# A change to a kernel

A Trainium2 kernel in raw Bass. Each change is traced through the code before it is run; then its result is given, and at the end why.

## The kernel

This version passes the check below. Parts that the changes do not touch are left out, as marked.

~~~python
from contextlib import ExitStack
import concourse.bass as bass
from concourse import mybir
F32 = mybir.dt.float32
F32R = mybir.dt.float32r
I32 = mybir.dt.int32
ALU = mybir.AluOpType
ACT = mybir.ActivationFunctionType
AX = mybir.AxisListType
P = 128
EPS = 1e-5
BLOCK = 64
RING = 3
FILLER = -3.0e38
TAKEN = 3.0e38
LN_SUMS, LN_STATS, LN_AGGR, LN_DONE = 2, 6, 10, 14
def post_ln_kernel(nc, x, up_q, up_scale, b_up, up_a, up_b, dn_q, dn_scale, b_down, dn_a, dn_b,
                   w_key, w_value, w_output, w_shift, gate, time_decay, time_first, ln_gamma,
                   ln_beta, gate_w, w1, b1, w2, b2, sw1, sb1, sw2, sb2, out):
    B, T, D = x.shape
    H = up_q.shape[0]
    R = up_a.shape[1]
    S = w_key.shape[0]
    E = gate_w.shape[1]
    DT, TT, HT = D // P, T // P, H // P
    SHT = sw1.shape[1] // P
    NU = E + SHT
    assert (D, T, S, E, w1.shape[2], B) == (256, 512, 64, 8, P, 4)
    with ExitStack() as ctx:
        def sb(name, shape, dt=F32):
            return ctx.enter_context(nc.sbuf_tensor(name, shape, dt))
        def pair(name, shape):
            return sb(name + "_hi", shape, F32R), sb(name + "_lo", shape, F32R)
        def sem(name):
            return ctx.enter_context(nc.semaphore(name))
        def f32(ap):
            return ap.bitcast(F32)
        bank = {n: ctx.enter_context(nc.psum_tensor(n, [P, 512], F32))
                for n in ("T0", "T1", "U0", "U1", "D0", "D1", "M0", "M1")}
        Tb = [bank["T0"], bank["T1"]]
        Ub = [bank["U0"], bank["U1"]]
        Db = [bank["D0"], bank["D1"]]
        Mb = [bank["M0"], bank["M1"]]
        def tok(banks, t):
            return banks[t // 2][:, (t % 2) * D:(t % 2 + 1) * D]
        ident = sb("ident", [P, P])
        up_hl = pair("up_w", [P, DT, H])
        dn_hl = pair("dn_w", [P, HT, D])
# ... lines 49 to 53 left out
        w2_hl = pair("w2_w", [P, E, D])
        sw1_hl = pair("sw1_w", [P, DT, SHT * P])
        sw2_hl = pair("sw2_w", [P, SHT, D])
        b2_hl = pair("b2_rows", [P, D])
        bup_c = sb("bup_c", [P, HT])
# ... lines 59 to 66 left out
        def view(buf, at, *shape):
            n = shape[0] * (shape[1] if len(shape) > 1 else 1) * (shape[2] if len(shape) > 2 else 1)
            ap = buf[:, at:at + n]
            if len(shape) == 2:
                return ap.rearrange("p (a b) -> p a b", a=shape[0])
            if len(shape) == 3:
                return ap.rearrange("p (a b c) -> p a b c", a=shape[0], b=shape[1])
            return ap
        w1r = view(stage_moe, 0, E, DT, P)
        w2r = view(stage_moe, E * D, E, D)
        GB = 4
# ... lines 78 to 84 left out
        x2 = view(stage_q, 0, TT, D)
        x1 = view(stage_q, TT * D, TT, D)
# ... lines 87 to 95 left out
        rbuf = [r_01[:, 0, :], r_01[:, 1, :], view(stage_lora, 2 * H, T)]
# ... lines 97 to 102 left out
        obuf = sb("obuf", [P, TT, D])
# ... lines 104 to 119 left out
        xin = sb("xin", [P, TT, D])
# ... lines 121 to 134 left out
        x3 = [x3_0, x1]
# ... lines 136 to 138 left out
        marked = sb("marked", [P, TT, 2 * E])
        chosen = sb("chosen", [P, TT, E])
        gexp = sb("gexp", [P, TT, E])
        gsum = sb("gsum", [P, TT])
        gates = sb("gates", [P, TT, E])
        gates_hi = sb("gates_hi", [P, TT, E], F32R)
        gAT_r = sb("gAT_r", [P, T], F32R)
        r_hi = [sb(f"r_hi{i}", [P, T], F32R) for i in range(RING)]
        r_lo = [sb(f"r_lo{i}", [P, T], F32R) for i in range(RING)]
        ysum = sb("ysum", [P, TT, D])
        stats = sb("stats", [P, TT, 6])
        mv = {n: sb(f"mv{n}", [P, TT, 2]) for n in range(1, 6)}
        veps = sb("veps", [P, TT])
        rstd = {n: sb(f"rstd{n}", [P, TT]) for n in range(1, 6)}
        ld_x = sem("ld_x")
        ld_up = sem("ld_up")
        ld_dn = sem("ld_dn")
        ld_l1 = sem("ld_l1")
        ld_bc = sem("ld_bc")
        ld_moe = sem("ld_moe")
        saved = sem("saved")
# ... lines 160 to 178 left out
        t_lo = {n: sem(f"lo_{n}") for n in t_ps}
        ln = {n: sem(f"ln{n}") for n in range(1, 6)}
# ... lines 181 to 192 left out
        hid_r = sem("hid_r")
        hid_hi = sem("hid_hi")
# ... lines 195 to 207 left out
        gT_sb = sem("gT_sb")
        g_bc = sem("g_bc")
        mhid_ps = sem("mhid_ps")
        mhid_r = sem("mhid_r")
# ... lines 212 to 215 left out
        LN_OF = {1: (attn_ps, Mb), 2: (ffn_ps, Db), 3: (shift_ps, Mb), 4: (out_ps, Mb),
                 5: (moe_ps, Db)}
        N_GATE, N_SOFT, N_KV = 21, 5, 3
        L0 = [("x_split",), ("xT",), ("energy",), ("softmax",), ("PT",), ("attn",),
              ("ln_stats", 1), ("ln_apply", 1), ("x1T",)]
        L1 = [("x2T",), ("shift",), ("ln_stats", 3), ("ln_apply", 3), ("zT",), ("kv",), ("wkv",),
              ("outp",), ("ln_stats", 4), ("ln_apply", 4), ("x3T",), ("logits",), ("gating",),
              ("gT",)]
        def units(b, up, down, n, before=(), after=()):
            res = [(up, b, k) for k in range(LAG)] + list(before)
            for k in range(n):
                res += ([(up, b, k + LAG)] if k + LAG < n else []) + [(down, b, k)]
            return res
        LAG = 2
        def dense(f, m):
            res = units(f, "up", "down", HT) if f is not None else []
            if m is not None:
                rest = units(m, "eup", "edown", NU, before=[("gbias", m)])
                if f is not None:
                    res = res[:-2] + [rest[0], res[-2], rest[1], res[-1], ("ln_stats", f, 2), ("ln_apply", f, 2)]
                    rest = rest[LAG:]
                res += rest + [("ln_stats", m, 5), ("ln_apply", m, 5)]
            else:
                res += [("ln_stats", f, 2), ("ln_apply", f, 2)]
            return res
        def of(b, steps):
            return [(s[0], b, *s[1:]) for s in steps]
        def woven(main, side, at):
            res = []
            for i, s in enumerate(main):
                res.append(s)
                res += [side[n] for n, a in enumerate(at) if a == i]
            return res
        PLAN = {
            "start": [("x_split", 0), ("xT", 0), ("energy", 0), ("fold_up", 0), ("softmax", 0), ("PT", 0),
                      ("attn", 0), ("ln_stats", 0, 1), ("fold_down", 0), ("ln_apply", 0, 1), ("x1T", 0),
                      ("fold_l1", 0)],
            "first": [0, 1, 3, 4, 5, 7, 9, 11, 16],
            "L1": [0, 1, 2, 3, 4, 5, 6, 7, 8, 9, 10, 11, 12, 13],
            "L0": [20, 21, 24, 25, 27, 30, 32, 33, 39],
            "L1_last": [19, 20, 22, 23, 24, 26, 27, 29, 30, 31, 33, 34, 35, 37],
            "moe": 12,
        }
        PROLOGUE = PLAN["start"] + woven(dense(0, None), of(1, L0), PLAN["first"])
        PROLOGUE.insert(len(PLAN["start"]) + PLAN["moe"], ("fold_moe", 0))
        def middle(i):
            return woven(dense(i + 1, i), of(i, L1) + of(i + 2, L0), PLAN["L1"] + PLAN["L0"])
        LAST = (woven(dense(B - 1, B - 2), of(B - 2, L1) + of(B - 1, L1), PLAN["L1"] + PLAN["L1_last"])
                + dense(None, B - 1))
        def slot(b):
            return 1 if isinstance(b, int) and b == B - 1 else 0
        def run(eng, ops):
            for s in PROLOGUE:
                if s[0] in ops:
                    ops[s[0]](*s[1:])
            for i in range(B - 2):
                for s in middle(i):
                    if s[0] in ops:
                        ops[s[0]](*s[1:])
            for s in LAST:
                if s[0] in ops:
                    ops[s[0]](*s[1:])
        block = ctx.enter_context(nc.Block())
        @block.sync
        def _(sp):
            def load_x(b):
                sp.dma_start(xin[:], x[b].rearrange("(t p) d -> p t d", p=P)).then_inc(ld_x, 16)
            load_x(0)
            sp.dma_start(upq, up_q.rearrange("(k p) d -> p k d", p=P)).then_inc(ld_up, 16)
            sp.dma_start(ups[:], up_scale.rearrange("(k p) c -> p k c", p=P)).then_inc(ld_up, 16)
            sp.wait_ge(zeroed, 1)
            sp.dma_start(upa[:, :, 0:R], up_a.rearrange("(t p) r -> p t r", p=P)).then_inc(ld_up, 16)
            sp.dma_start(upb[0:R, :], up_b).then_inc(ld_up, 16)
            sp.dma_start(bup_c[:], b_up.rearrange("(k p) -> p k", p=P),
                         allow_slow_non_contiguous=True).then_inc(ld_up, 16)
            sp.dma_start(dnq, dn_q.rearrange("(t p) h -> p t h", p=P)).then_inc(ld_dn, 16)
            sp.dma_start(dns[:], dn_scale.rearrange("(t p) c -> p t c", p=P)).then_inc(ld_dn, 16)
            sp.dma_start(dna[:, :, 0:R], dn_a.rearrange("(k p) r -> p k r", p=P)).then_inc(ld_dn, 16)
            sp.dma_start(dnb[0:R, :], dn_b).then_inc(ld_dn, 16)
            sp.dma_start(w1r, w1.rearrange("e (t p) h -> p e t h", p=P)).then_inc(ld_moe, 16)
            sp.dma_start(w2r, w2.rearrange("e p d -> p e d")).then_inc(ld_moe, 16)
            sp.dma_start(sw1r, sw1.rearrange("(t p) h -> p t h", p=P)).then_inc(ld_moe, 16)
            sp.dma_start(sw2r, sw2.rearrange("(t p) d -> p t d", p=P)).then_inc(ld_moe, 16)
            sp.dma_start(b2r[1:1 + E, :], b2).then_inc(ld_moe, 16)
            sp.dma_start(b2r[1 + E:1 + 2 * E, :], b2).then_inc(ld_moe, 16)
            sp.dma_start(b2r[1 + 2 * E:2 + 2 * E, :], sb2.rearrange("(a d) -> a d", a=1)).then_inc(ld_moe, 16)
            sp.dma_start(b1_c[:, 0:E], b1.rearrange("e p -> p e"),
                         allow_slow_non_contiguous=True).then_inc(ld_moe, 16)
            sp.dma_start(b1_c[:, E:NU], sb1.rearrange("(k p) -> p k", p=P),
                         allow_slow_non_contiguous=True).then_inc(ld_moe, 16)
            sp.dma_start(gwr[:], gate_w.rearrange("(t p) e -> p t e", p=P)).then_inc(ld_moe, 16)
            sp.wait_ge(ln[1], LN_SUMS)
            load_x(1)
            def save(b):
                sp.wait_ge(ln[5], b * LN_DONE + LN_DONE)
                sp.dma_start(out[b].rearrange("(t p) d -> p t d", p=P), obuf[:]).then_inc(saved, 16)
            for i in range(B - 2):
                sp.wait_ge(ln[1], (i + 1) * LN_DONE + LN_SUMS)
                sp.dma_start(xin[:], x.rearrange("b (t p) d -> b p t d", p=P)[bass.ds(i + 2, 1)].rearrange("a p t d -> (a p) t d")).then_inc(ld_x, 16)
                sp.wait_ge(ln[5], i * LN_DONE + LN_DONE)
                sp.dma_start(out.rearrange("b (t p) d -> b p t d", p=P)[bass.ds(i, 1)].rearrange("a p t d -> (a p) t d"), obuf[:]).then_inc(saved, 16)
            for b in (B - 2, B - 1):
                save(b)
            sp.wait_ge(saved, 16 * (B + 1))
        @block.gpsimd
        def _(pool):
            g = nc.gpsimd
            g.memset(ident[:], 0.0).then_inc(id_ready, 1)
            pool.wait_ge(id_ready, 1)
            g.affine_select(out=ident[:], in_=ident[:], compare_op=ALU.not_equal, fill=1.0, base=0,
                            pattern=[[-1, P]], channel_multiplier=1).then_inc(id_ready, 1)
            for zero in (upa, upb, dna, dnb, b2r[:]):
# ... lines 328 to 331 left out
            def x_split(b):
                pool.wait_ge(ld_x, b * 16 + 16)
                if not (isinstance(b, int) and b < 2):
                    pool.wait_ge(shift_ps, (b - 2) * 2 + 2)
                g.tensor_copy(x_hl[0][:], xin[:]).then_inc(x_parts, 1)
                pool.wait_ge(x_parts, b * 2 + 1)
                g.tensor_tensor(x_hl[1][:], xin[:], f32(x_hl[0][:]), ALU.subtract).then_inc(x_parts, 1)
            def ln_stats(b, n):
                if n == 1:
                    pool.wait_ge(const_ready, 3)
                pool.wait_ge(ln[n], b * LN_DONE + LN_AGGR)
                g.tensor_scalar(veps[:], mv[n][:, :, 1], EPS, None, ALU.add).then_inc(ln_eps[n], 1)
                pool.wait_ge(ln_eps[n], b + 1)
                g.tensor_tensor(rstd[n][:], veps[:], mhalf[:], ALU.pow).then_inc(ln_r[n], 1)
            def bias_row(b):
                pool.wait_ge(ld_bc, 16 * 5)
                if isinstance(b, int) and b == 0:
                    pool.wait_ge(dn_lo, 4)
                else:
                    pool.wait_ge(ln[2], (b - 1) * LN_DONE + LN_SUMS)
                pool.wait_ge(ln[1], b * LN_DONE + LN_DONE)
                for t in range(TT):
                    op = g.tensor_tensor(x1res[:, t, :], x1[:, t, :], bdown_bc[:], ALU.add)
                    op.then_inc(res1, 1)
            def keep_row(b):
                pool.wait_ge(fold_a, 3)
                pool.wait_ge(fold_v, 8)
                pool.wait_ge(ln[2], b * LN_DONE + LN_DONE)
                for t in range(TT):
                    g.tensor_tensor(x2keep[:, t, :], x2[:, t, :], keep_bc[:], ALU.mult).then_inc(keep2, 1)
            def fold_moe(_):
                pool.wait_ge(ld_moe, 16 * 10)
                parts = [(gw_hl, gwr), (b2_hl, b2r), (w1_hl, w1r), (w2_hl, w2r), (sw1_hl, sw1r),
                         (sw2_hl, sw2r)]
                for n, (hl, raw) in enumerate(parts):
                    g.tensor_copy(hl[0][:], raw[:]).then_inc(wsplit, 1)
                    pool.wait_ge(wsplit, 2 * n + 1)
                    g.tensor_tensor(hl[1][:], raw[:], f32(hl[0][:]), ALU.subtract).then_inc(wsplit, 1)
            def fold_l1(_):
                pool.wait_ge(l1_ps, 2)
                g.memset(gA[:], 0.0).then_inc(const_ready, 1)
                pool.wait_ge(const_ready, 4)
                g.memset(gA[:, :, 1 + 2 * E:2 + 2 * E], 1.0).then_inc(const_ready, 1)
                g.memset(gB[:], 0.0).then_inc(const_ready, 1)
            def gT(b):
                pool.wait_ge(gT_sb, b * 3 + 1)
                for e in range(GB):
                    g.drain()
                    g.partition_broadcast(gbc[:, e, :], gAT[32 * e:32 * e + 1, :],
                                          channels=P).then_inc(g_bc, 1)
                g.drain()
            def eup(b, k):
                if k + GB < E:
                    pool.wait_ge(gT_sb, b * 3 + 2)
                    pool.wait_ge(mhid_g, b * E + k + 1)
                    g.drain()
                    g.partition_broadcast(gbc[:, k, :], gBT[32 * k:32 * k + 1, :],
                                          channels=P).then_inc(g_bc, 1)
                    g.drain()
            def ln_apply(b, n):
                if n == 1:
                    bias_row(b)
                if n == 2:
                    keep_row(b)
# ... lines 396 to 398 left out
        def _(act):
            a = nc.scalar
            for dst, src in ((bdown_bc, b_down), (gate_bc, gate), (gamma_bc, ln_gamma),
                             (beta_bc, ln_beta)):
                act.dma_start(dst[:], src.rearrange("(a d) -> a d", a=1).to_broadcast((P, D))).then_inc(ld_bc, 16)
            act.dma_start(gate_c[:, 0:DT], gate.rearrange("(t p) -> p t", p=P),
                          allow_slow_non_contiguous=True).then_inc(ld_bc, 16)
# ... lines 406 to 412 left out
            def turned(name, hl, b):
                for t in range(DT):
                    act.wait_ge(t_ps[name], b * DT + t + 1)
                    a.activation(hl[0][:, t, :], Tb[t][:], ACT.Copy).then_inc(t_hi[name], 1)
            def softmax(b):
                act.wait_ge(soft_v, b * N_SOFT + 2)
                for i in range(DT):
                    a.activation(prob[:, i, :], Mb[0][:, i * D:(i + 1) * D], ACT.Exp, bias=nmx[:, i:i + 1],
                                 accum_out=esum[:, i:i + 1]).then_inc(soft_e, 1)
            def PT(b):
                act.wait_ge(PT_ps, b + 1)
                a.activation(PT_hl[0][:].rearrange("p t d -> p (t d)"), Mb[1][:], ACT.Copy).then_inc(PT_hi, 1)
            def fold_up(_):
                act.wait_ge(lora_t, 1)
                a.activation(upaT[:], Db[1][:, 0:D], ACT.Copy).then_inc(lora_sb, 1)
                for i in range(2):
                    act.wait_ge(lora_t, 2 + i)
                    a.activation(dnaT[:, i * 512:(i + 1) * 512], Ub[i][:], ACT.Copy).then_inc(lora_sb, 1)
                for n in range(4):
                    act.wait_ge(up_ps, n + 1)
                    a.activation(up_hl[0][:, n // 2, (n % 2) * 512:(n % 2 + 1) * 512], (Db + Ub)[n][:],
                                 ACT.Copy).then_inc(up_hi, 1)
            def fold_down(_):
                for n in range(4):
                    act.wait_ge(dn_ps, n + 1)
                    a.activation(dn_hl[0][:, 2 * n:2 * n + 2, :].rearrange("p k d -> p (k d)"),
                                 (Db + Ub)[n][:], ACT.Copy).then_inc(dn_hi, 1)
                act.wait_ge(ld_bc, 16 * 5)
                a.activation(gate_bc[:], gate_bc[:], ACT.Tanh, scale=0.5).then_inc(fold_a, 1)
                a.activation(gate_c[:, DT:2 * DT], gate_c[:, 0:DT], ACT.Tanh, scale=0.5).then_inc(fold_a, 1)
                act.wait_ge(ld_l1, 16 * 7)
                a.activation(tdec[:, 1:2], tdec[:, 0:1], ACT.Exp).then_inc(fold_a, 1)
            def fold_l1(_):
                act.wait_ge(l1_ps, 1)
                a.activation(sh_hl[0][:].rearrange("p t d -> p (t d)"), Mb[0][:], ACT.Copy).then_inc(l1_hi, 1)
                act.wait_ge(l1_ps, 2)
                a.activation(kv_hl[0][:].rearrange("p t d -> p (t d)"), Mb[1][:, 0:D], ACT.Copy).then_inc(l1_hi, 1)
                a.activation(wo_hl[0][:], Mb[1][:, D:2 * D], ACT.Copy).then_inc(l1_hi, 1)
            def up(b, k):
                act.wait_ge(hid_ps, b * HT + k + 1)
                a.activation(rbuf[k % RING], Ub[k % 2][:], ACT.Relu, bias=bup_c[:, k:k + 1]).then_inc(hid_r, 1)
                act.wait_ge(hid_r, b * HT + k + 1)
                a.activation(r_hi[k % RING][:], rbuf[k % RING], ACT.Copy).then_inc(hid_hi, 1)
            def kv(b):
                act.wait_ge(kv_ps, b + 1)
                a.activation(tanh_k[S:2 * S, :], Mb[0][S:2 * S, :], ACT.Tanh, bias=kvc[S:2 * S, 1:2],
                             scale=0.5).then_inc(kv_act, 1)
                act.wait_ge(kv_act, b * 2 + 1)
                a.activation(ex_k[0:S, :], tanh_k[S:2 * S, :], ACT.Exp, bias=kvc[S:2 * S, 2:3],
                             scale=kvc[S:2 * S, 2:3]).then_inc(kv_act, 1)
            def states_hi(b):
                act.wait_ge(kv_v, b * N_KV + 2)
                a.activation(st_hl[0:S, :], states[0:S, :], ACT.Copy).then_inc(st_hi, 1)
            def gating(b):
                act.wait_ge(gate_v, b * N_GATE + 11)
                a.activation(gexp[:], gexp[:], ACT.Exp).then_inc(gate_e, 1)
            def gT(b):
                act.wait_ge(gT_ps, b * 2 + 1)
                a.activation(gAT, Tb[0][:], ACT.Copy).then_inc(gT_sb, 1)
                act.wait_ge(gT_ps, b * 2 + 2)
                a.activation(gBT, Tb[1][:], ACT.Copy).then_inc(gT_sb, 1)
                a.activation(gAT_r[:], Tb[0][:], ACT.Copy).then_inc(gT_sb, 1)
            def eup(b, k):
                r = (HT + k) % RING
                act.wait_ge(mhid_ps, b * NU + k + 1)
                a.activation(rbuf[r], Ub[k % 2][:], ACT.Gelu, bias=b1_c[:, k:k + 1]).then_inc(mhid_r, 1)
                if k < E:
                    act.wait_ge(mhid_g, b * E + k + 1)
                else:
                    act.wait_ge(mhid_r, b * NU + k + 1)
                a.activation(r_hi[r][:], rbuf[r], ACT.Copy).then_inc(mhid_hi, 1)
            run(act, {
                "xT": lambda b: turned("xT", xT_hl, b), "x1T": lambda b: turned("x1T", x1T_hl, b),
                "x2T": lambda b: turned("x2T", x2T_hl, b), "zT": lambda b: turned("zT", zT_hl, b),
                "x3T": lambda b: turned("x3T", x3T_hl[slot(b)], b), "softmax": softmax, "PT": PT,
# ... lines 488 to 490 left out
        def _(dve):
            v = nc.vector
            v.memset(pad[:], 0.0).then_inc(saved, 16)
            v.memset(decay[:], 1.0).then_inc(const_ready, 1)
            def turned(name, hl, b):
                for t in range(DT):
                    dve.wait_ge(t_hi[name], b * DT + t + 1)
                    v.tensor_tensor(hl[1][:, t, :], Tb[t][:], f32(hl[0][:, t, :]), ALU.subtract).then_inc(t_lo[name], 1)
            def ln_stats(b, n):
                ready, banks = LN_OF[n]
                res = {1: xin, 2: x1res, 3: x2keep, 4: x2, 5: x3[slot(b)]}[n]
                base = b * LN_DONE
                if n == 2:
                    dve.wait_ge(res1, b * TT + TT)
                if n == 3:
                    dve.wait_ge(keep2, b * TT + TT)
                for i in range(2):
                    dve.wait_ge(ready, b * 2 + i + 1)
                    v.tensor_tensor(ysum[:, 2 * i:2 * i + 2, :].rearrange("p t d -> p (t d)"), banks[i][:],
                                    res[:, 2 * i:2 * i + 2, :].rearrange("p t d -> p (t d)"),
                                    ALU.add).then_inc(ln[n], 1)
                for t in range(TT):
                    dve.wait_ge(ln[n], base + t // 2 + 1 if t < 2 else base + LN_SUMS + t - 2 + (0 if t == 2 else 0))
                    v.bn_stats(stats[:, t, :], ysum[:, t, :]).then_inc(ln[n], 1)
                for t in range(TT):
                    dve.wait_ge(ln[n], base + LN_SUMS + TT)
                    v.bn_aggr(mv[n][:, t, :], stats[:, t, :]).then_inc(ln[n], 1)
            def ln_apply(b, n):
                dst = {1: x1, 2: x2, 3: z, 4: x3[slot(b)], 5: obuf}[n]
                if n == 5:
                    dve.wait_ge(saved, b * 16 + 16)
                dve.wait_ge(ln_r[n], b + 1)
                for t in range(TT):
                    v.tensor_scalar(dst[:, t, :], ysum[:, t, :], mv[n][:, t, 0:1], rstd[n][:, t:t + 1],
                                    ALU.subtract, ALU.mult).then_inc(ln[n], 1)
            def softmax(b):
                base = b * N_SOFT
                dve.wait_ge(energy_ps, b + 1)
                v.tensor_reduce(mx[:], Mb[0][:].rearrange("p (i j) -> p i j", i=DT), AX.X, ALU.max).then_inc(soft_v, 1)
                dve.wait_ge(soft_v, base + 1)
                v.tensor_scalar(nmx[:], mx[:], -1.0, None, ALU.mult).then_inc(soft_v, 1)
                dve.wait_ge(soft_e, b * DT + DT)
                v.reciprocal(erec[:], esum[:]).then_inc(soft_v, 1)
                dve.wait_ge(soft_v, base + 3)
                for i in range(DT):
                    v.tensor_scalar(prob[:, i, :], prob[:, i, :], erec[:, i:i + 1], None, ALU.mult).then_inc(soft_v, 1)
            def PT(b):
                dve.wait_ge(PT_hi, b + 1)
                v.tensor_tensor(PT_hl[1][:].rearrange("p t d -> p (t d)"), Mb[1][:],
                                f32(PT_hl[0][:]).rearrange("p t d -> p (t d)"), ALU.subtract).then_inc(PT_lo, 1)
            def dequant(dst, q, scale, n):
                v.scalar_tensor_tensor(
                    out=dst.rearrange("p k (c j) -> p (k c) j", j=BLOCK),
                    in0=q.rearrange("p k (c j) -> p (k c) j", j=BLOCK), scalar=-7.5,
                    in1=scale[:].rearrange("p k (c a) -> p (k c) a", a=1).to_broadcast((P, n, BLOCK)),
                    op0=ALU.add, op1=ALU.mult).then_inc(fold_v, 1)
            def fold_up(_):
                dve.wait_ge(ld_up, 16 * 5)
                dequant(wq, upq, ups, HT * D // BLOCK)
                for n in range(4):
                    dst = (slice(None), n // 2, slice((n % 2) * 512, (n % 2 + 1) * 512))
                    dve.wait_ge(up_hi, n + 1)
                    v.tensor_tensor(up_hl[1][dst], (Db + Ub)[n][:], f32(up_hl[0][dst]), ALU.subtract).then_inc(up_lo, 1)
            def fold_down(_):
                dve.wait_ge(ld_dn, 16 * 4)
# ... lines 556 to 566 left out
                for t in range(DT):
                    v.tensor_scalar(shr[:, t, :], shr[:, t, :], gate_c[:, t:t + 1], None, ALU.mult).then_inc(fold_v, 1)
                v.tensor_tensor(kvb, kvr[:], beta_bc[:], ALU.mult).then_inc(fold_v, 1)
                v.tensor_tensor(kvr[:], kvr[:], gamma_bc[:], ALU.mult).then_inc(fold_v, 1)
                dve.wait_ge(fold_v, 8)
                v.tensor_reduce(kvc[:, 0:1], kvb, AX.X, ALU.add).then_inc(fold_v, 1)
                dve.wait_ge(fold_v, 9)
                v.tensor_scalar(kvc[:, 1:2], kvc[:, 0:1], 0.5, None, ALU.mult).then_inc(fold_v, 1)
                dve.wait_ge(fold_a, 3)
                v.tensor_scalar(kvc[:, 2:3], tdec[:, 1:2], -0.5, None, ALU.mult).then_inc(fold_v, 1)
                dve.wait_ge(const_ready, 3)
                v.tensor_scalar(decay[0:S, :], decay[0:S, :], tdec[0:S, 1:2], None, ALU.mult).then_inc(fold_v, 1)
            def fold_l1(_):
                dve.wait_ge(l1_hi, 1)
                v.tensor_tensor(sh_hl[1][:].rearrange("p t d -> p (t d)"), Mb[0][:],
                                f32(sh_hl[0][:]).rearrange("p t d -> p (t d)"), ALU.subtract).then_inc(l1_lo, 1)
                dve.wait_ge(l1_hi, 3)
                v.tensor_tensor(kv_hl[1][:].rearrange("p t d -> p (t d)"), Mb[1][:, 0:D],
                                f32(kv_hl[0][:]).rearrange("p t d -> p (t d)"), ALU.subtract).then_inc(l1_lo, 1)
                v.tensor_tensor(wo_hl[1][:], Mb[1][:, D:2 * D], f32(wo_hl[0][:]), ALU.subtract).then_inc(l1_lo, 1)
            def up(b, k):
                dve.wait_ge(hid_hi, b * HT + k + 1)
                r = k % RING
                v.tensor_tensor(r_lo[r][:], rbuf[r], f32(r_hi[r][:]), ALU.subtract).then_inc(hid_lo, 1)
            def recur(b):
                dve.wait_ge(kv_act, b * 2 + 2)
                if isinstance(b, int) and b == 0 or True:
                    dve.wait_ge(fold_v, 12)
                v.scalar_tensor_tensor(out=wkv[0:S, :], in0=Mb[0][0:S, :], scalar=kvc[0:S, 0:1],
                                       in1=ex_k[0:S, :], op0=ALU.add, op1=ALU.mult).then_inc(kv_v, 1)
                dve.wait_ge(kv_v, b * N_KV + 1)
                v.tensor_tensor_scan(states[0:S, :], decay[0:S, :], wkv[0:S, :], 0.0, ALU.mult, ALU.add).then_inc(kv_v, 1)
                dve.wait_ge(st_hi, b + 1)
                v.tensor_tensor(st_hl[S:2 * S, :], states[0:S, :], f32(st_hl[0:S, :]), ALU.subtract).then_inc(kv_v, 1)
            def gating(b):
                base, n = b * N_GATE, [0]
                def step(op):
                    op.then_inc(gate_v, 1)
                    n[0] += 1
                def settle():
                    dve.wait_ge(gate_v, base + n[0])
                dve.wait_ge(logit_ps, b + 1)
                dve.wait_ge(const_ready, 6)
# ... lines 610 to 631 left out
                step(v.tensor_copy(gates_hi[:], gates[:]))
                step(v.tensor_copy(gA[:].rearrange("p t (j c) -> p t j c", c=32)[:, :, :, 0], gates[:, :, 0:4]))
                step(v.tensor_copy(gB[:].rearrange("p t (j c) -> p t j c", c=32)[:, :, :, 0], gates[:, :, 4:8]))
                settle()
                step(v.tensor_copy(gA[:, :, 1:1 + E], f32(gates_hi[:])))
                step(v.tensor_tensor(gA[:, :, 1 + E:1 + 2 * E], gates[:], f32(gates_hi[:]), ALU.subtract))
                while n[0] < N_GATE:
                    step(v.memset(pad[:], 0.0))
            def eup(b, k):
                r = (HT + k) % RING
                if k < E:
                    dve.wait_ge(mhid_r, b * NU + k + 1)
                    dve.wait_ge(g_bc, b * E + k + 1)
                    v.tensor_tensor(rbuf[r], rbuf[r], gbc[:, k % GB, :], ALU.mult).then_inc(mhid_g, 1)
                dve.wait_ge(mhid_hi, b * NU + k + 1)
                v.tensor_tensor(r_lo[r][:], rbuf[r], f32(r_hi[r][:]), ALU.subtract).then_inc(mhid_lo, 1)
            run(dve, {
                "xT": lambda b: turned("xT", xT_hl, b), "x1T": lambda b: turned("x1T", x1T_hl, b),
                "x2T": lambda b: turned("x2T", x2T_hl, b), "zT": lambda b: turned("zT", zT_hl, b),
                "x3T": lambda b: turned("x3T", x3T_hl[slot(b)], b), "softmax": softmax, "PT": PT,
                "ln_stats": ln_stats, "ln_apply": ln_apply, "fold_up": fold_up, "fold_down": fold_down,
                "fold_l1": fold_l1, "up": up, "wkv": recur, "gating": gating, "eup": eup})
        @block.tensor
        def _(pe):
            mm = nc.tensor.matmul
            def three(dst, w_hl, m_hl, cols, rows, first, last):
                for i, (w, m) in enumerate(((0, 0), (0, 1), (1, 0))):
                    op = mm(dst, w_hl[w][cols], m_hl[m][rows], start=first and i == 0,
                            stop=last and i == 2, skip_group_check=True)
                return op
            def turn(src, name, after, b, count):
                for t in range(DT):
                    for c in range(TT):
                        if t == 0:
                            pe.wait_ge(after, b * count + count - TT + c + 1)
                        op = nc.tensor.transpose(Tb[t][:, c * P:(c + 1) * P], src[:, c, t * P:(t + 1) * P], ident[:])
                    op.then_inc(t_ps[name], 1)
            def xT(b):
                pe.wait_ge(id_ready, 2)
                pe.wait_ge(ld_x, b * 16 + 16)
                for t in range(DT):
                    for c in range(TT):
                        op = nc.tensor.transpose(Tb[t][:, c * P:(c + 1) * P], xin[:, c, t * P:(t + 1) * P], ident[:])
                    op.then_inc(t_ps["xT"], 1)
            def energy(b):
                pe.wait_ge(x_parts, b * 2 + 2)
                for i in range(DT):
                    for c in range(TT):
                        op = three(Mb[0][:, i * D:(i + 1) * D], x_hl, x_hl, (slice(None), c, slice(i * P, (i + 1) * P)),
                                   (slice(None), c, slice(None)), c == 0, c == TT - 1)
                op.then_inc(energy_ps, 1)
            def PT(b):
                pe.wait_ge(soft_v, b * N_SOFT + 5)
                for j in range(DT):
                    for i in range(DT):
                        op = nc.tensor.transpose(Mb[1][:, j * D + i * P:j * D + (i + 1) * P],
                                                 prob[:, i, j * P:(j + 1) * P], ident[:])
                op.then_inc(PT_ps, 1)
            def attn(b):
                pe.wait_ge(PT_lo, b + 1)
                pe.wait_ge(t_lo["xT"], b * DT + DT)
                for c in range(TT):
                    for j in range(DT):
                        op = three(tok(Mb, c), xT_hl, PT_hl, (slice(None), j, slice(c * P, (c + 1) * P)),
                                   (slice(None), j, slice(None)), j == 0, j == DT - 1)
                    if c % 2:
                        op.then_inc(attn_ps, 1)
# ... lines 699 to 733 left out
            def fold_l1(_):
                pe.wait_ge(ln[1], LN_SUMS)
                pe.wait_ge(fold_v, 8)
                for t in range(DT):
# ... lines 738 to 745 left out
                op.then_inc(l1_ps, 1)
            def x1T(b):
                turn(x1, "x1T", ln[1], b, LN_DONE)
            def up(b, k):
                if k == 0:
                    pe.wait_ge(dn_lo, 4)
                    pe.wait_ge(t_lo["x1T"], b * DT + DT)
                if k >= 2:
                    pe.wait_ge(hid_r, b * HT + k - 1)
                for t in range(DT):
                    op = three(Ub[k % 2][:], up_hl, x1T_hl, (slice(None), t, slice(k * P, (k + 1) * P)),
                               (slice(None), t, slice(None)), t == 0, t == DT - 1)
                op.then_inc(hid_ps, 1)
            def down_of(k, r, hl, first, last):
                for c in range(TT):
                    op = three(tok(Db, c), (r_hi[r], r_lo[r]), hl, (slice(None), slice(c * P, (c + 1) * P)),
                               (slice(None), k if hl is not sw2_hl else k - E, slice(None)), first and c % 2 == 0, last)
                    if last and c % 2:
                        op.then_inc(moe_ps if hl is not dn_hl else ffn_ps, 1)
            def down(b, k):
                pe.wait_ge(hid_lo, b * HT + k + 1)
                down_of(k, k % RING, dn_hl, k == 0, k == HT - 1)
            def x2T(b):
                turn(x2, "x2T", ln[2], b, LN_DONE)
            def shift(b):
                pe.wait_ge(l1_lo, 3)
                pe.wait_ge(t_lo["x2T"], b * DT + DT)
                for c in range(TT):
                    s = (c + TT // 2) % TT
                    for t in range(DT):
                        op = three(tok(Mb, c), x2T_hl, sh_hl, (slice(None), t, slice(s * P, (s + 1) * P)),
                                   (slice(None), t, slice(None)), t == 0, t == DT - 1)
                    if c % 2:
                        op.then_inc(shift_ps, 1)
            def zT(b):
                turn(z, "zT", ln[3], b, LN_DONE)
            def kv(b):
                pe.wait_ge(t_lo["zT"], b * DT + DT)
                for t in range(DT):
                    op = three(Mb[0][:], kv_hl, zT_hl, (slice(None), t, slice(None)), (slice(None), t, slice(None)),
                               t == 0, t == DT - 1)
                op.then_inc(kv_ps, 1)
            def outp(b):
                pe.wait_ge(kv_v, b * N_KV + 3)
                for c in range(TT):
                    for n in range(2):
                        op = mm(tok(Mb, c), st_hl[:, c * P:(c + 1) * P], wo_hl[n][:], start=n == 0, stop=n == 1,
                                skip_group_check=True)
                    if c % 2:
                        op.then_inc(out_ps, 1)
            def x3T(b):
                turn(x3[slot(b)], "x3T", ln[4], b, LN_DONE)
            def logits(b):
                pe.wait_ge(wsplit, 12)
                pe.wait_ge(t_lo["x3T"], b * DT + DT)
                for c in range(TT):
                    for t in range(DT):
                        op = three(Mb[1][:, c * E:(c + 1) * E], x3T_hl[slot(b)], gw_hl,
                                   (slice(None), t, slice(c * P, (c + 1) * P)), (slice(None), t, slice(None)),
                                   t == 0, t == DT - 1)
                op.then_inc(logit_ps, 1)
            def gT(b):
                pe.wait_ge(gate_v, b * N_GATE + N_GATE)
                for n, src in enumerate((gA, gB)):
                    for c in range(TT):
                        op = nc.tensor.transpose(Tb[n][:, c * P:(c + 1) * P], src[:, c, :], ident[:])
                    op.then_inc(gT_ps, 1)
            def eup(b, k):
                if k == 0:
                    pe.wait_ge(wsplit, 12)
                if k >= 2:
                    pe.wait_ge(mhid_r, b * NU + k - 1)
                elif not (isinstance(b, int) and b == B - 1):
                    pe.wait_ge(hid_r, (b + 1) * HT + HT - 1 + k)
                w, cols = (w1_hl, (slice(None), k)) if k < E else (sw1_hl, (slice(None),))
                for t in range(DT):
                    at = (*cols, t, slice(None)) if k < E else (slice(None), t, slice((k - E) * P, (k - E + 1) * P))
                    op = three(Ub[k % 2][:], w, x3T_hl[slot(b)], at, (slice(None), t, slice(None)), t == 0, t == DT - 1)
                op.then_inc(mhid_ps, 1)
            def gbias(b):
                pe.wait_ge(gT_sb, b * 3 + 3)
                pe.wait_ge(ln[2], (b + 1) * LN_DONE + LN_SUMS) if not (isinstance(b, int) and b == B - 1) else \
                    pe.wait_ge(ln[5], (b - 1) * LN_DONE + LN_SUMS)
                for c in range(TT):
                    for n in range(2):
                        mm(tok(Db, c), gAT_r[:, c * P:(c + 1) * P], b2_hl[n][:], start=n == 0 and c % 2 == 0, stop=False,
                           skip_group_check=True)
            def edown(b, k):
                pe.wait_ge(mhid_lo, b * NU + k + 1)
                down_of(k, (HT + k) % RING, w2_hl if k < E else sw2_hl, False, k == NU - 1)
            run(pe, {"xT": xT, "energy": energy, "PT": PT, "attn": attn, "fold_up": fold_up, "fold_down": fold_down,
                     "fold_l1": fold_l1, "x1T": x1T, "up": up, "down": down, "x2T": x2T, "shift": shift, "zT": zT,
                     "kv": kv, "outp": outp, "x3T": x3T, "logits": logits, "gT": gT, "eup": eup, "gbias": gbias,
                     "edown": edown})
_INS = ["L0_attn_x", "L0_ffn_w_up_q", "L0_ffn_w_up_scale", "L0_ffn_b_up", "L0_ffn_w_up_lora_a",
        "L0_ffn_w_up_lora_b", "L0_ffn_w_down_q", "L0_ffn_w_down_scale", "L0_ffn_b_down",
        "L0_ffn_w_down_lora_a", "L0_ffn_w_down_lora_b", "L1_attn_W_key", "L1_attn_W_value",
        "L1_attn_W_output", "L1_attn_W_shift", "L1_attn_gate", "L1_attn_time_decay",
        "L1_attn_time_first", "L1_attn_ln_gamma", "L1_attn_ln_beta", "L1_ffn_gate_w", "L1_ffn_w1",
        "L1_ffn_b1", "L1_ffn_w2", "L1_ffn_b2", "L1_ffn_shared_w1", "L1_ffn_shared_b1",
        "L1_ffn_shared_w2", "L1_ffn_shared_b2"]
def kernel(**inputs):
# ... lines 848 to 852 left out
    for name in _INS:
        a = np.ascontiguousarray(inputs[name])
        arrays[f"in_{name}"] = a
        args.append(nc.dram_tensor(f"in_{name}", a.shape, mybir.dt.from_np(a.dtype), kind="ExternalInput").ap())
    shape = inputs["L0_attn_x"].shape
    args.append(nc.dram_tensor("out_x", shape, F32, kind="ExternalOutput").ap())
# ... lines 859 to 862 left out
~~~

## The check

Each version is built for the chip and then run in the instruction-level simulator with its race detector on. The run must end, and the outputs must be finite and agree with the reference within bounds. A version can fail by a data race, a semaphore race, a deadlock, NaN or inf, wrong values, a read of memory that it has not written, or a refusal by the build. The simulator fills memory that was never written with NaN and refuses most reads of bytes that still belong to an earlier tile.

## Change 1, to the kernel above

~~~diff
--- before.py
+++ after.py
@@ -145,7 +145,6 @@
         gAT_r = sb("gAT_r", [P, T], F32R)
         r_hi = [sb(f"r_hi{i}", [P, T], F32R) for i in range(RING)]
         r_lo = [sb(f"r_lo{i}", [P, T], F32R) for i in range(RING)]
-        ysum = sb("ysum", [P, TT, D])
         stats = sb("stats", [P, TT, 6])
         mv = {n: sb(f"mv{n}", [P, TT, 2]) for n in range(1, 6)}
         veps = sb("veps", [P, TT])
@@ -227,16 +226,19 @@
                 res += ([(up, b, k + LAG)] if k + LAG < n else []) + [(down, b, k)]
             return res
         LAG = 2
-        def dense(f, m):
-            res = units(f, "up", "down", HT) if f is not None else []
+        def dense(m, f):
+            res = []
             if m is not None:
-                rest = units(m, "eup", "edown", NU, before=[("gbias", m)])
-                if f is not None:
-                    res = res[:-2] + [rest[0], res[-2], rest[1], res[-1], ("ln_stats", f, 2), ("ln_apply", f, 2)]
+                res = units(m, "eup", "edown", NU, before=[("gbias", m)])
+            if f is not None:
+                rest = units(f, "up", "down", HT)
+                if m is not None:
+                    res[-2:] = [rest[0], res[-2], rest[1], res[-1]]
                     rest = rest[LAG:]
-                res += rest + [("ln_stats", m, 5), ("ln_apply", m, 5)]
-            else:
-                res += [("ln_stats", f, 2), ("ln_apply", f, 2)]
+            if m is not None:
+                res += [("ln_stats", m, 5), ("ln_apply", m, 5)]
+            if f is not None:
+                res += rest + [("ln_stats", f, 2), ("ln_apply", f, 2)]
             return res
         def of(b, steps):
             return [(s[0], b, *s[1:]) for s in steps]
@@ -251,24 +253,25 @@
                       ("attn", 0), ("ln_stats", 0, 1), ("fold_down", 0), ("ln_apply", 0, 1), ("x1T", 0),
                       ("fold_l1", 0)],
             "first": [0, 1, 3, 4, 5, 7, 9, 11, 16],
-            "L1": [0, 1, 2, 3, 4, 5, 6, 7, 8, 9, 10, 11, 12, 13],
-            "L0": [20, 21, 24, 25, 27, 30, 32, 33, 39],
-            "L1_last": [19, 20, 22, 23, 24, 26, 27, 29, 30, 31, 33, 34, 35, 37],
+            "second": [0, 1, 2, 3, 4, 5, 6, 7, 9, 10, 11, 12, 14, 17],
+            "L0": [0, 1, 2, 4, 6, 8, 10, 11, 13],
+            "L1": [14, 15, 17, 18, 20, 24, 25, 27, 30, 31, 33, 34, 36, 38],
+            "last": [0, 1, 3, 4, 6, 7, 8, 10, 12, 13, 15, 16, 18, 20],
             "moe": 12,
         }
-        PROLOGUE = PLAN["start"] + woven(dense(0, None), of(1, L0), PLAN["first"])
+        PROLOGUE = PLAN["start"] + woven(dense(None, 0), of(1, L0), PLAN["first"])
         PROLOGUE.insert(len(PLAN["start"]) + PLAN["moe"], ("fold_moe", 0))
+        PROLOGUE += woven(dense(None, 1), of(0, L1), PLAN["second"])
         def middle(i):
-            return woven(dense(i + 1, i), of(i, L1) + of(i + 2, L0), PLAN["L1"] + PLAN["L0"])
-        LAST = (woven(dense(B - 1, B - 2), of(B - 2, L1) + of(B - 1, L1), PLAN["L1"] + PLAN["L1_last"])
-                + dense(None, B - 1))
+            return woven(dense(i - 1, i + 1), of(i + 1, L0) + of(i, L1), PLAN["L0"] + PLAN["L1"])
+        LAST = woven(dense(B - 2, None), of(B - 1, L1), PLAN["last"]) + dense(B - 1, None)
         def slot(b):
             return 1 if isinstance(b, int) and b == B - 1 else 0
         def run(eng, ops):
             for s in PROLOGUE:
                 if s[0] in ops:
                     ops[s[0]](*s[1:])
-            for i in range(B - 2):
+            for i in range(1, B - 1):
                 for s in middle(i):
                     if s[0] in ops:
                         ops[s[0]](*s[1:])
@@ -309,11 +312,11 @@
             def save(b):
                 sp.wait_ge(ln[5], b * LN_DONE + LN_DONE)
                 sp.dma_start(out[b].rearrange("(t p) d -> p t d", p=P), obuf[:]).then_inc(saved, 16)
-            for i in range(B - 2):
-                sp.wait_ge(ln[1], (i + 1) * LN_DONE + LN_SUMS)
-                sp.dma_start(xin[:], x.rearrange("b (t p) d -> b p t d", p=P)[bass.ds(i + 2, 1)].rearrange("a p t d -> (a p) t d")).then_inc(ld_x, 16)
-                sp.wait_ge(ln[5], i * LN_DONE + LN_DONE)
-                sp.dma_start(out.rearrange("b (t p) d -> b p t d", p=P)[bass.ds(i, 1)].rearrange("a p t d -> (a p) t d"), obuf[:]).then_inc(saved, 16)
+            for i in range(1, B - 1):
+                sp.wait_ge(ln[1], i * LN_DONE + LN_SUMS)
+                sp.dma_start(xin[:], x.rearrange("b (t p) d -> b p t d", p=P)[bass.ds(i + 1, 1)].rearrange("a p t d -> (a p) t d")).then_inc(ld_x, 16)
+                sp.wait_ge(ln[5], (i - 1) * LN_DONE + LN_DONE)
+                sp.dma_start(out.rearrange("b (t p) d -> b p t d", p=P)[bass.ds(i - 1, 1)].rearrange("a p t d -> (a p) t d"), obuf[:]).then_inc(saved, 16)
             for b in (B - 2, B - 1):
                 save(b)
             sp.wait_ge(saved, 16 * (B + 1))
@@ -450,9 +453,9 @@
                 a.activation(wo_hl[0][:], Mb[1][:, D:2 * D], ACT.Copy).then_inc(l1_hi, 1)
             def up(b, k):
                 act.wait_ge(hid_ps, b * HT + k + 1)
-                a.activation(rbuf[k % RING], Ub[k % 2][:], ACT.Relu, bias=bup_c[:, k:k + 1]).then_inc(hid_r, 1)
+                a.activation(rbuf[(NU + k) % RING], Ub[k % 2][:], ACT.Relu, bias=bup_c[:, k:k + 1]).then_inc(hid_r, 1)
                 act.wait_ge(hid_r, b * HT + k + 1)
-                a.activation(r_hi[k % RING][:], rbuf[k % RING], ACT.Copy).then_inc(hid_hi, 1)
+                a.activation(r_hi[(NU + k) % RING][:], rbuf[(NU + k) % RING], ACT.Copy).then_inc(hid_hi, 1)
             def kv(b):
                 act.wait_ge(kv_ps, b + 1)
                 a.activation(tanh_k[S:2 * S, :], Mb[0][S:2 * S, :], ACT.Tanh, bias=kvc[S:2 * S, 1:2],
@@ -473,7 +476,7 @@
                 a.activation(gBT, Tb[1][:], ACT.Copy).then_inc(gT_sb, 1)
                 a.activation(gAT_r[:], Tb[0][:], ACT.Copy).then_inc(gT_sb, 1)
             def eup(b, k):
-                r = (HT + k) % RING
+                r = k % RING
                 act.wait_ge(mhid_ps, b * NU + k + 1)
                 a.activation(rbuf[r], Ub[k % 2][:], ACT.Gelu, bias=b1_c[:, k:k + 1]).then_inc(mhid_r, 1)
                 if k < E:
@@ -498,30 +501,31 @@
                     v.tensor_tensor(hl[1][:, t, :], Tb[t][:], f32(hl[0][:, t, :]), ALU.subtract).then_inc(t_lo[name], 1)
             def ln_stats(b, n):
                 ready, banks = LN_OF[n]
+                y = {1: x1, 2: x2, 3: z, 4: x3[slot(b)], 5: obuf}[n]
                 res = {1: xin, 2: x1res, 3: x2keep, 4: x2, 5: x3[slot(b)]}[n]
                 base = b * LN_DONE
                 if n == 2:
                     dve.wait_ge(res1, b * TT + TT)
                 if n == 3:
                     dve.wait_ge(keep2, b * TT + TT)
+                if n == 5:
+                    dve.wait_ge(saved, b * 16 + 16)
                 for i in range(2):
                     dve.wait_ge(ready, b * 2 + i + 1)
-                    v.tensor_tensor(ysum[:, 2 * i:2 * i + 2, :].rearrange("p t d -> p (t d)"), banks[i][:],
+                    v.tensor_tensor(y[:, 2 * i:2 * i + 2, :].rearrange("p t d -> p (t d)"), banks[i][:],
                                     res[:, 2 * i:2 * i + 2, :].rearrange("p t d -> p (t d)"),
                                     ALU.add).then_inc(ln[n], 1)
                 for t in range(TT):
-                    dve.wait_ge(ln[n], base + t // 2 + 1 if t < 2 else base + LN_SUMS + t - 2 + (0 if t == 2 else 0))
-                    v.bn_stats(stats[:, t, :], ysum[:, t, :]).then_inc(ln[n], 1)
+                    dve.wait_ge(ln[n], base + t // 2 + 1)
+                    v.bn_stats(stats[:, t, :], y[:, t, :]).then_inc(ln[n], 1)
                 for t in range(TT):
                     dve.wait_ge(ln[n], base + LN_SUMS + TT)
                     v.bn_aggr(mv[n][:, t, :], stats[:, t, :]).then_inc(ln[n], 1)
             def ln_apply(b, n):
                 dst = {1: x1, 2: x2, 3: z, 4: x3[slot(b)], 5: obuf}[n]
-                if n == 5:
-                    dve.wait_ge(saved, b * 16 + 16)
                 dve.wait_ge(ln_r[n], b + 1)
                 for t in range(TT):
-                    v.tensor_scalar(dst[:, t, :], ysum[:, t, :], mv[n][:, t, 0:1], rstd[n][:, t:t + 1],
+                    v.tensor_scalar(dst[:, t, :], dst[:, t, :], mv[n][:, t, 0:1], rstd[n][:, t:t + 1],
                                     ALU.subtract, ALU.mult).then_inc(ln[n], 1)
             def softmax(b):
                 base = b * N_SOFT
@@ -586,7 +590,7 @@
                 v.tensor_tensor(wo_hl[1][:], Mb[1][:, D:2 * D], f32(wo_hl[0][:]), ALU.subtract).then_inc(l1_lo, 1)
             def up(b, k):
                 dve.wait_ge(hid_hi, b * HT + k + 1)
-                r = k % RING
+                r = (NU + k) % RING
                 v.tensor_tensor(r_lo[r][:], rbuf[r], f32(r_hi[r][:]), ALU.subtract).then_inc(hid_lo, 1)
             def recur(b):
                 dve.wait_ge(kv_act, b * 2 + 2)
@@ -638,7 +642,7 @@
                 while n[0] < N_GATE:
                     step(v.memset(pad[:], 0.0))
             def eup(b, k):
-                r = (HT + k) % RING
+                r = k % RING
                 if k < E:
                     dve.wait_ge(mhid_r, b * NU + k + 1)
                     dve.wait_ge(g_bc, b * E + k + 1)
@@ -669,6 +673,8 @@
             def xT(b):
                 pe.wait_ge(id_ready, 2)
                 pe.wait_ge(ld_x, b * 16 + 16)
+                if not (isinstance(b, int) and b < 2):
+                    pe.wait_ge(gT_sb, (b - 2) * 3 + 3)
                 for t in range(DT):
                     for c in range(TT):
                         op = nc.tensor.transpose(Tb[t][:, c * P:(c + 1) * P], xin[:, c, t * P:(t + 1) * P], ident[:])
@@ -752,6 +758,8 @@
                     pe.wait_ge(t_lo["x1T"], b * DT + DT)
                 if k >= 2:
                     pe.wait_ge(hid_r, b * HT + k - 1)
+                elif not (isinstance(b, int) and b < 2):
+                    pe.wait_ge(mhid_r, (b - 2) * NU + NU - 1 + k)
                 for t in range(DT):
                     op = three(Ub[k % 2][:], up_hl, x1T_hl, (slice(None), t, slice(k * P, (k + 1) * P)),
                                (slice(None), t, slice(None)), t == 0, t == DT - 1)
@@ -764,8 +772,12 @@
                         op.then_inc(moe_ps if hl is not dn_hl else ffn_ps, 1)
             def down(b, k):
                 pe.wait_ge(hid_lo, b * HT + k + 1)
-                down_of(k, k % RING, dn_hl, k == 0, k == HT - 1)
+                if k == 0 and not (isinstance(b, int) and b < 2):
+                    pe.wait_ge(ln[5], (b - 2) * LN_DONE + LN_SUMS)
+                down_of(k, (NU + k) % RING, dn_hl, k == 0, k == HT - 1)
             def x2T(b):
+                if not (isinstance(b, int) and b == B - 1):
+                    pe.wait_ge(t_lo["x1T"], (b + 1) * DT + DT)
                 turn(x2, "x2T", ln[2], b, LN_DONE)
             def shift(b):
                 pe.wait_ge(l1_lo, 3)
@@ -832,7 +844,7 @@
                            skip_group_check=True)
             def edown(b, k):
                 pe.wait_ge(mhid_lo, b * NU + k + 1)
-                down_of(k, (HT + k) % RING, w2_hl if k < E else sw2_hl, False, k == NU - 1)
+                down_of(k, k % RING, w2_hl if k < E else sw2_hl, False, k == NU - 1)
             run(pe, {"xT": xT, "energy": energy, "PT": PT, "attn": attn, "fold_up": fold_up, "fold_down": fold_down,
                      "fold_l1": fold_l1, "x1T": x1T, "up": up, "down": down, "x2T": x2T, "shift": shift, "zT": zT,
                      "kv": kv, "outp": outp, "x3T": x3T, "logits": logits, "gT": gT, "eup": eup, "gbias": gbias,
~~~

### Trace

1. The diff, hunk by hunk.
- `ysum` is removed.
- `dense(m, f)` now runs expert units of batch m before FFN units of batch f.
- PLAN, PROLOGUE, middle and LAST are reordered; the loop is `range(1, B - 1)`, so i = 1, 2.
- sync: load and save indices are shifted by one.
- ACT and DVE `up` use ring slot `(NU + k) % RING`; `eup` uses `k % RING`.
- DVE `ln_stats` writes its sum into the destination (x1, x2, z, x3, obuf); the `saved` wait moves there; the bn_stats wait becomes `base + t // 2 + 1`; `ln_apply` works in place.
- PE gains waits in xT (gT_sb), up (mhid_r), down (ln[5]) and x2T (t_lo x1T); edown uses `k % RING`.

2. The schedule. HT = 1024/128 = 8, from `dnaT` halves and `up_hl` covering 1024 columns. `sw2r` and NU = 8 + SHT; SHT is not printed. `dense(0, 1)` for NU = 10 has res of 1 + 2 + 20 = 23 entries before the splice, then 2 more, then 2 LN steps, then 14 of rest and 2 more. That is 2 eup, gbias, 8 (edown paired with eup) ×2, two last downs with two ups: indices 0 to 24; LN 5 at 25, 26; then up/down pairs 27 to 38 plus LN 2 at 41, 42.
The last PLAN indices 38 and 20 are in range. `dense(B - 2, None)` has 25 entries, index 20 fits. `dense(None, 1)` has 2 + 14 + 2 = 18 unit entries at most: 2 + 6×2 + 2 = 16, then LN at 16, 17; index 17 is in range. So every step is emitted.

3. Order across the middle trip i = 1: dense(0, 2), with L0 of 2 and L1 of 1. L0 steps sit at 0, 1, 2, 4, 6, 8, 10, 11, 13, so x1T(2) comes after 13, before up(2, 0), which is spliced at 22. Then L1(1) runs from 14 to 38: x2T(1) after 14, gT(1) after 38. Does L1(1) need FFN of 1 done? PROLOGUE runs dense(None, 1) with ln_apply(1, 2) at its end, so yes. Trip i = 2: dense(1, 3), L0(3), L1(2). LAST: dense(2), L1(3), dense(3).

4. x3 life. `slot(b)` picks x3_0 for b < 3 and x1 for b = 3. Does x3(1), written by L1(1), clash with x3(0), still in use by dense(0)? `ln_stats(0, 5)` is at 25, reading x3[0] as residual. L1(1) steps: x2T 14, shift 15, ln_stats 3 at 17, ln_apply 3 at 18, zT 20, kv 24, wkv 25, outp 27, ln_stats 4 at 30, ln_apply 4 at 31, x3T 33, logits 34, gating 36, gT 38. DVE's ln_stats(1, 4) at 30 follows ln_stats(0, 5) at 25 on one queue. The earlier reader of x3 is a residual add, whose completion is closed by DVE's bn_stats waits on ln[5]. PE's readers of x3(0) in x3T are complete by t_lo. x3T_hl(0) is read by eup(0, k), the last at index 17, and rewritten by turned("x3T", 1) after 33. ACT's write follows t_ps x3T, which PE raises after its eup matmuls in order; PE matmuls complete in program order, so this closes.

5. x1 life. Now sums are written into x1 in ln_stats(b, 1), before the apply. Earlier readers of x1(b−1): turn x1T on PE, and Pool's bias_row. In the prologue, `ln_stats(1, 1)` is at index 9 of "first" (the seventh entry; L0's ln_stats is its index 6). dense(None, 0) started after x1T(0). What makes DVE's write of x1(1) wait for x1T(0)? DVE's turned("x1T", 0) waits t_hi, itself after t_ps x1T(0). What makes it wait for bias_row(0), Pool's read of x1(0) into x1res? bias_row increments res1; DVE waits res1 only in ln_stats(b, 2). For b = 0 that is at the end of dense(None, 0), index 16, while the sum for ln_stats(1, 1) is issued after index 9.6. Pool's `energy` input closes this instead: energy(1) waits `x_parts` ≥ 4, and x_split(1) follows bias_row(0) on Pool's FIFO queue. attn(1) hangs on energy, softmax and PT, and the sum waits `attn_ps`. Before ln_stats(2, 1) DVE has also waited `res1` in ln_stats(1, 2). One more question arises in the prologue: ln_stats(0, 1) now writes x1, bytes TT*D onward of `stage_q`, before fold_down(0). Where upq and dnq lie is in lines left out, so nothing is concluded.

7. Correction to step 2: `units` for NU = 10 gives 21 entries, 23 after the splice. So up(f, 0) is at 19, LN 5 at 23 and 24, `rest` at 25 to 38, LN 2 at 39 and 40. The conclusions of steps 3 and 4 stand (x3 sum at 30, after 23).

8. x2, z and obuf. ln_stats(2, 2) at 39 writes x2 after ln_stats(1, 4) at 30 read it. keep_row(1) was waited through `keep2` in ln_stats(1, 3), and x2T(1) through `t_hi`. z(b) is written after turned("zT", b − 1). For obuf, `dve.wait_ge(saved, b * 16 + 16)` now precedes the sums: b = 0 is met by the pad memset's 16, b = 1 by save 0. `base + t // 2 + 1` gives 1, 1, 2, 2, which matches the two sums.

9. Rings. up uses slots 1, 2, 0, … and eup 0, 1, 2, …; eup(0, 9) is slot 0, up(2, 0) slot 1, whose last user is eup(0, 7), and edown(0, 7) is issued before up(2, 0) on PE. up(2, 7) is slot 2 and eup(1, 0) slot 0, last used by up(2, 5). Going from batch 0 to 1, all downs precede up(1, 0). Db: `down` at k = 0 waits ln[5] of b − 2 at LN_SUMS; gbias waits ln[2] of b + 1. Both agree with the order. Ub: up(2, 0) waits `mhid_r` ≥ 9, up(2, 1) ≥ 10; eup(1, 0) waits `hid_r` ≥ 23. These close.

10. sync: i = 1 waits ln[1] ≥ 16, loads x[2], waits ln[5] ≥ 14, saves 0; i = 2 waits 30, loads x[3], saves 1. x_split(2) waits shift_ps ≥ 2, met in the prologue. No cycle appears.

11. Tb, the banks of all turns. The order on PE is:
- prologue ends x1T(1), x2T(0), zT(0), x3T(0), gT(0);
- trip 1: xT(2), x1T(2), x2T(1), …, gT(1);
- trip 2: xT(3), x1T(3), x2T(2), …, gT(2);
- LAST: x2T(3), zT(3), ….

xT(2) waits gT_sb ≥ 3, xT(3) waits ≥ 6. x2T(b) for b < 3 waits t_lo of x1T(b + 1). For b = 3 the guard `if not (isinstance(b, int) and b == B - 1)` skips any wait, yet the last readers of Tb are then ACT's three copies of gT(2).

12. Does something else order those copies before x2T(3)? "last" begins at 0, so PE issues eup(2, 0), x2T(3), eup(2, 1), shift(3), then gbias(2), whose `gT_sb` ≥ 9 wait comes too late. eup(2, 0) waits wsplit and hid_r ≥ 31, from up(3, 7), earlier on ACT than gT(2). x2T(3) waits only ln[2] from ln_apply(3, 2). DVE there waits `ln_r[2]`, raised by Pool's ln_stats(3, 2) after Pool's gT(2), and that waits `gT_sb, b * 3 + 1` = 7. So only the first copy, Tb[0] to gAT, is ordered. `ffn_ps`, `res1` and ln[2] add nothing from ACT after gT.

13. Hence `a.activation(gBT, Tb[1][:], …)` and `a.activation(gAT_r[:], Tb[0][:], …)` (increments 8 and 9) have no path to x2T(3)'s transposes into Tb[0] and Tb[1]. ScalarE reading a bank and quadrant that TensorE writes is the collision the Trainium skill's PSUM page describes, where semaphore guards are asked for by bank. Pool's four broadcasts make an overlap in time unlikely, but no semaphore orders it. In the old plan L1 of the last batch began at index 19, behind gbias's wait.

14. Weighing: rings, Ub, Db, x1, x2, obuf and sync counts close; layout of `stage_q` is unseen. The remaining fault is an unordered read and write of Tb at the seam between trip 2 and LAST, present in the semaphore graph whatever the timing. The forecast is a data race on PSUM bank T0 or T1, with a pass left only if the detector judges by time alone.

Verdict before the run: it fails with a data race (chance of passing: 22 in 100).

### Result

The version failed with a data race.

~~~text
PsumBankConflict: PSUM bank conflict (core 0): PE WRITE(T0) and the earlier Activation READ(T0) both use PSUM bank 0, partitions 0-31, and nothing orders them: the earlier instruction is Activation instruction #200 and engine PE is only synchronized with Activation instructions through #198.
Prior Instruction I-784 : ACT Activation out=[dt.float32r@gAT_r_set:[[512, 128], [1, 512]]] in=[dt.float32@T0_set:[[512, 128], [1, 512]], 0, 1, 0] func=ActivationFunctionType.Copy  update:S[gT_sb]++1
Current Instruction I-3784 :  PE Matmult wait:S[ln2]>=53 out=[dt.float32@T0_set:[[512, 128], [1, 128]]] in=[dt.float32@ident_set:[[128, 128], [1, 128]], dt.float32@stage_q_set:[[4096, 128], [1, 128]]] start_tensor_calc=True stop_tensor_calc=True is_transpose=True tile_size=(128, 128) tile_position=(0, 0) 
~~~

## Trying a fix

Steps 11 to 13 found this. Activation #200 is the `gAT_r` copy of gT(2), the read of T0; PE has followed Activation only through #198. PE's I-3784 is x2T(3), waiting `ln2` ≥ 53. It needs `gT_sb` ≥ 9, which also covers T1.

~~~diff
--- before.py
+++ after.py
@@ -779,4 +779,6 @@
                 if not (isinstance(b, int) and b == B - 1):
                     pe.wait_ge(t_lo["x1T"], (b + 1) * DT + DT)
+                else:
+                    pe.wait_ge(gT_sb, (b - 1) * 3 + 3)
                 turn(x2, "x2T", ln[2], b, LN_DONE)
             def shift(b):
~~~

For b = 3 the new wait is `gT_sb` ≥ 9, the last of the three copies of gT(2). The transposes those copies need are issued earlier on PE, in trip 2, so no cycle arises. Later Tb writers already follow a `t_lo` wait. Mb, Ub, Db and `obuf` counts in LAST recount clean. What remains is a hidden fault after x2T(3), likely only in left-out buffer layouts such as `x3T_hl[1]`. Chance of passing: 88 in 100.

The patched version passed the check.

The pass confirms that the missing order at x2T(3) was the only fault the check still met; the patched version was not run on a chip. The patch cures the fault for `Tb[0]` and `Tb[1]` together, since `gT_sb` ≥ 9 counts all three copies. It gives up only the chance that x2T(3)'s transposes overlap the second and third copies. The reordered plan and the in-place sums stay.

## Why change 1 failed

Rule: a PE write and a ScalarE read of one PSUM bank and quadrant need an order. The check enforces it, and the Trainium skill's PSUM page states it.

In the passing kernel, DVE's eup(2, 0), with its wait on `mhid_r`, came before ln_stats(3, 2). ACT raises that `mhid_r` after its gT copies, so `ln[2]` covered them. The new plan has eup(2, 0) in `LAST`, after ln_apply(3, 2) of trip 2.

The trace in hindsight. The trace's forecast was right, by the right cause. Steps 11 to 13 decided it, including that only the first copy is ordered.

Step 2: "`dense(B - 2, None)` has 25 entries" is false: with the assumed NU = 10 it has 23. Its LN positions were already corrected in step 7; by the same recount the splice index 22 in step 3 is 19, and the index 25 of ln_stats(0, 5) in step 4 is 23.

Step 5: "bytes TT*D onward" has the wrong unit: `view` slices columns of `stage_q`, so `x1` begins at element TT*D of each partition's row. Its "index 9.6" is no index: ln_stats(1, 1) follows entry 9.

Step 12: "hid_r ≥ 31, from up(3,7)" is false: increment 31 is up(3, 6).

Step 13: "behind gbias's wait" is false: in the old plan gbias(2) is entry 20, and x2T(3) follows entry 19, ahead of it. DVE's eup(2, 0) protected it.

NU = 10 rests on the shape of `sw1`, which is not printed, and the rest of the `stage_q` layout on left-out lines. The patched version's pass settles the layout doubt as far as the check goes.

To carry over. When a schedule is reordered, find for every PSUM bank the last reader before each new writer, the last batch's excepted branch included. Follow the writer's waits to that reader's final increment, since a chain may cover only the first of several copies.
